# Layer 1 epilogue: sharing the output bias, residual add, squaring and the first half of the h2 split among GpSimd, ScalarE and VectorE

A Trainium2 kernel in raw Bass, reviewed for correctness before it was run.

## The reference

~~~python
import numpy as np
import jax
import jax.numpy as jnp
def _softmax(x, axis=-1):
    return jax.nn.softmax(x, axis=axis)
def _gelu(x):
    return jax.nn.gelu(x, approximate=True)
def _silu(x):
    return jax.nn.silu(x)
def _sigmoid(x):
    return jax.nn.sigmoid(x)
def _layernorm(x, axis=-1, eps=1e-05):
    m = jnp.mean(x, axis=axis, keepdims=True)
    v = jnp.var(x, axis=axis, keepdims=True)
    return (x - m) / jnp.sqrt(v + eps)
def _scatter_add(tgt, idx, src, axis=0):
    return tgt.at[idx].add(src)
def _segment_sum(src, seg, n):
    return jax.ops.segment_sum(src, seg, n)
kernel_name = 'mk_adj_resnorm_d2_adj_r2_51872e'
def setup_inputs(seed: int=0):
    np.random.seed(seed)
    _w = jnp.asarray
    def _rec_inputs():
        import jax
        import jax.numpy as jnp
        _gk = jax.random.key(seed)
        x = -0.000929 + 1 * jax.random.normal(jax.random.fold_in(_gk, 1), (8, 1024, 64), jnp.float32)
        _a = jax.random.bernoulli(jax.random.fold_in(_gk, 2), 0.00195312, (1024, 1024))
        _a = jnp.logical_or(_a, jnp.swapaxes(_a, -1, -2))
        _a = jnp.logical_or(_a, jnp.eye(1024, dtype=bool))
        _af = _a.astype(jnp.float32)
        adj = _af
        return (x, adj)
    x, adj = _rec_inputs()
    def _L0_gnn_setup():
        import jax, jax.numpy as jnp
        import numpy as np
        NEG = -1000000000.0
        key = jax.random.key(seed)
        ks = jax.random.split(key, 14)
        B, N, E, NF, NH = (8, 1024, 64, 64, 64)
        x = jax.random.normal(ks[0], (B, N, NF), dtype=jnp.float32)
        base = jax.nn.one_hot(jax.random.randint(ks[1], (N,), 0, E), E, dtype=jnp.float32)
        extra = (jax.random.uniform(ks[2], (N, E)) < 0.03).astype(jnp.float32)
        H = jnp.clip(base + extra, 0.0, 1.0)
        adj = (jax.random.uniform(ks[3], (N, N)) < 0.01).astype(jnp.float32)
        adj = jnp.clip(adj + jnp.eye(N, dtype=jnp.float32), 0.0, 1.0)
        s_in = 1.0 / np.sqrt(NF)
        s_h = 1.0 / np.sqrt(NH)
        W = jax.random.normal(ks[4], (NF, NH), dtype=jnp.float32) * s_in
        W_ind = jax.random.normal(ks[5], (NF, NH), dtype=jnp.float32) * s_in
        a_node = jax.random.normal(ks[6], (NH,), dtype=jnp.float32) * s_h
        a_gn = jax.random.normal(ks[7], (NH,), dtype=jnp.float32) * s_h
        a_ge = jax.random.normal(ks[8], (NH,), dtype=jnp.float32) * s_h
        fcW = jax.random.normal(ks[9], (NH, 2 * NH), dtype=jnp.float32) * s_h
        fcb = jnp.zeros((2 * NH,), dtype=jnp.float32)
        av = jax.random.normal(ks[10], (2 * NH,), dtype=jnp.float32) / np.sqrt(2 * NH)
        return {'x': x, 'H': H, 'adj': adj, 'nhid': NH, 'W': W, 'W_ind': W_ind, 'a_node': a_node, 'a_gn': a_gn, 'a_ge': a_ge, 'fcW': fcW, 'fcb': fcb, 'av': av}
    _L0_gnn_all = _L0_gnn_setup()
    _L0_gnn_in = {k: v for k, v in _L0_gnn_all.items() if k in ('H', 'W', 'W_ind', 'a_node', 'a_gn', 'a_ge', 'fcW', 'fcb', 'av')}
    del _L0_gnn_all
    def _L1_gnn_setup():
        import jax, jax.numpy as jnp
        import numpy as np
        NEG_INF = -1e+16
        def gat_layer(x, graph, W, b):
            h = x @ W
            s = jnp.einsum('bnd,bmd->bnm', h, h) * graph
            s = jnp.where(s == 0.0, NEG_INF, s)
            a = jax.nn.softmax(s, axis=2)
            return jnp.einsum('bnm,bmd->bnd', a, h) + b
        key = jax.random.key(seed)
        k1, k2, k3, k4, k5, k6 = jax.random.split(key, 6)
        B, N, C_IN, HID, HEADS, C_OUT = (16, 512, 64, 128, 8, 64)
        flow_x = jax.random.normal(k1, (B, N, C_IN), dtype=jnp.float32)
        graph = jax.random.randint(k2, (N, N), 0, 2).astype(jnp.float32)
        Wh = jax.random.normal(k3, (HEADS, C_IN, HID), dtype=jnp.float32)
        bh = jax.random.normal(k4, (HEADS, HID), dtype=jnp.float32)
        W_out = jax.random.normal(k5, (HID * HEADS, C_OUT), dtype=jnp.float32)
        b_out = jax.random.normal(k6, (C_OUT,), dtype=jnp.float32)
        return {'flow_x': flow_x, 'graph': graph, 'Wh': Wh, 'bh': bh, 'W_out': W_out, 'b_out': b_out}
    _L1_gnn_all = _L1_gnn_setup()
    _L1_gnn_in = {k: v for k, v in _L1_gnn_all.items() if k in ('Wh', 'bh', 'W_out', 'b_out')}
    del _L1_gnn_all
    return {'x': x, 'adj': adj, 'L0_gnn_H': _L0_gnn_in['H'], 'L0_gnn_W': _L0_gnn_in['W'], 'L0_gnn_W_ind': _L0_gnn_in['W_ind'], 'L0_gnn_a_node': _L0_gnn_in['a_node'], 'L0_gnn_a_gn': _L0_gnn_in['a_gn'], 'L0_gnn_a_ge': _L0_gnn_in['a_ge'], 'L0_gnn_fcW': _L0_gnn_in['fcW'], 'L0_gnn_fcb': _L0_gnn_in['fcb'], 'L0_gnn_av': _L0_gnn_in['av'], 'L1_gnn_Wh': _L1_gnn_in['Wh'], 'L1_gnn_bh': _L1_gnn_in['bh'], 'L1_gnn_W_out': _L1_gnn_in['W_out'], 'L1_gnn_b_out': _L1_gnn_in['b_out']}
def reference(x, adj, L0_gnn_H, L0_gnn_W, L0_gnn_W_ind, L0_gnn_a_node, L0_gnn_a_gn, L0_gnn_a_ge, L0_gnn_fcW, L0_gnn_fcb, L0_gnn_av, L1_gnn_Wh, L1_gnn_bh, L1_gnn_W_out, L1_gnn_b_out):
    import jax
    import jax.numpy as jnp
    def _L0_gnn_ref(x, H, adj, nhid, W, W_ind, a_node, a_gn, a_ge, fcW, fcb, av):
        import jax, jax.numpy as jnp
        import numpy as np
        NEG = -1000000000.0
        h = x @ W
        maskEN = H.T
        s = jax.nn.leaky_relu(h @ a_node, 0.2)
        logits = jnp.where(maskEN[None, :, :] > 0, s[:, None, :], NEG)
        alpha = jax.nn.softmax(logits, axis=-1)
        agg = jnp.einsum('ben,bnf->bef', alpha, h)
        beta = jax.nn.sigmoid((h @ a_gn)[:, None, :] + (agg @ a_ge)[:, :, None])
        all_he = beta[..., None] * h[:, None, :, :] + (1.0 - beta[..., None]) * agg[:, :, None, :]
        deg = jnp.maximum(adj.sum(-1), 1.0)[:, None]
        industry = jnp.einsum('nm,bmf->bnf', adj / deg, x @ W_ind)
        all_he = jax.nn.elu(all_he)
        he = jax.nn.elu(agg)
        def attn_scores(f):
            return jnp.tanh(f @ fcW + fcb) @ av
        se = attn_scores(he)
        logits2 = jnp.where(H[None, :, :] > 0, se[:, None, :], NEG)
        coefs1 = jax.nn.softmax(logits2, axis=-1)
        g = jnp.einsum('bne,benf->bnf', coefs1, all_he)
        pair = jnp.stack([industry, g], axis=2)
        coefs2 = jax.nn.softmax(attn_scores(pair), axis=-1)
        out = jnp.einsum('bnk,bnkf->bnf', coefs2, pair)
        return out
    def _L1_gnn_ref(flow_x, graph, Wh, bh, W_out, b_out):
        import jax, jax.numpy as jnp
        import numpy as np
        NEG_INF = -1e+16
        def gat_layer(x, graph, W, b):
            h = x @ W
            s = jnp.einsum('bnd,bmd->bnm', h, h) * graph
            s = jnp.where(s == 0.0, NEG_INF, s)
            a = jax.nn.softmax(s, axis=2)
            return jnp.einsum('bnm,bmd->bnd', a, h) + b
        heads = jax.vmap(lambda W, b: gat_layer(flow_x, graph, W, b))(Wh, bh)
        H, B, N, D = heads.shape
        cat = jnp.moveaxis(heads, 0, 2).reshape(B, N, H * D)
        x = jax.nn.leaky_relu(cat, negative_slope=0.01)
        out = gat_layer(x, graph, W_out, b_out)
        return jax.nn.leaky_relu(out, negative_slope=0.01)
    x = _layernorm(x + _L0_gnn_ref(x, L0_gnn_H, adj, 64, L0_gnn_W, L0_gnn_W_ind, L0_gnn_a_node, L0_gnn_a_gn, L0_gnn_a_ge, L0_gnn_fcW, L0_gnn_fcb, L0_gnn_av), axis=-1)
    x = _layernorm(x + _L1_gnn_ref(x, adj, L1_gnn_Wh, L1_gnn_bh, L1_gnn_W_out, L1_gnn_b_out), axis=-1)
    return x
_drawn_inputs = setup_inputs
def setup_inputs(seed=0):
    import zlib
    import numpy as np
    out = dict(_drawn_inputs(seed))
    spreads = {'L0_gnn_fcb': (0.0, 0.8)}
    factors = {'L0_gnn_a_ge': 3.797, 'L1_gnn_b_out': 7.49}
    for name, (base, spread) in spreads.items():
        noise = np.random.default_rng([zlib.crc32(name.encode()), seed]).standard_normal(out[name].shape)
        drawn = base * np.exp(spread * noise) if base else spread * noise
        out[name] = jnp.asarray(drawn.astype(out[name].dtype))
    for name, factor in factors.items():
        out[name] = (out[name] * factor).astype(out[name].dtype)
    return out
~~~

## The kernel before

This version passed the check below.

Parts that the change does not touch are left out, as marked.

~~~python
from contextlib import ExitStack
import concourse.bass as bass
from concourse import mybir
ALU = mybir.AluOpType
ACT = mybir.ActivationFunctionType
AX = mybir.AxisListType
F32 = mybir.dt.float32
F16 = mybir.dt.float16
BF16 = mybir.dt.bfloat16
P = 128
B, N, F = 8, 1024, 64
E = 64
NT = N // P
HEADS, HID = 8, 128
HALF = 512
K2 = E // 2
OFF = float(2 ** 53)
EPS = 1e-5
BIG = 3.0e38
class Net:
    pass
def setup(nc, g, s):
    with ExitStack() as ctx:
        def sb(name, shape, dt=F32):
            return ctx.enter_context(nc.sbuf_tensor(name, shape, dt))
        def sem(name):
            return ctx.enter_context(nc.semaphore(name))
        ps = ctx.enter_context(nc.psum_tensor("ps_setup", [P, 8, HALF], F32))
# ... lines 29 to 48 left out
        WEIGHTS = 15
# ... lines 50 to 181 left out
def layer0(nc, s):
    with ExitStack() as ctx:
        def sb(name, shape, dt=F32):
            return ctx.enter_context(nc.sbuf_tensor(name, shape, dt))
        def sem(name):
            return ctx.enter_context(nc.semaphore(name))
        ps = ctx.enter_context(nc.psum_tensor("ps_layer0", [P, 8, HALF], F32))
        def banks(a, rows=P):
            return ps[0:rows, a:a + 2, :].rearrange("p a n -> p (a n)")
        GATES, COEFS, SUMS, MISC = 0, 2, 4, 6
        BUFS, BUFS_W = 4, 8
        LAG_W, LAG_MERGE, LAG_SUM = 3, 4, 6
# ... lines 194 to 215 left out
        S = {n: sem("l0_" + n) for n in names}
        misc_full, misc_free = sem("l0_misc_full"), sem("l0_misc_free")
        PREP = "xT h2T s h2 alT agg q fc se p cT cbB".split()
        TAIL = "ind fg fi d oT".split()
        BOTH = "ind xT h2T s h2 alT agg q fg fc fi se d p oT cT cbB".split()
# ... lines 221 to 244 left out
        with nc.Block() as block:
# ... lines 246 to 276 left out
            def _(act):
                def slot(ph, k):
# ... lines 279 to 302 left out
                    if ph.prep:
# ... lines 304 to 339 left out
                        if k == 25:
                            full("cT")
                            nc.scalar.copy(cT[:, :], banks(MISC)).then_inc(misc_free, 1)
                        if k == 26:
                            act.wait_ge(misc_free, use["cT"] + 1)
                            nc.scalar.copy(cst[:, 1 - ph.par, :], cT[:, :]).then_inc(S["chi_rdy"], 1)
                in_order(act, slot)
            @block.vector
            def _(dve):
                def slot(ph, k):
                    b, use, i = ph.b, ph.use, K2 * ph.b + k
                    if ph.run:
# ... lines 352 to 354 left out
                        nc.vector.scalar_tensor_tensor(out=vb[:, k % BUFS, :], in0=h2T[:, ph.par, :], scalar=aggc[:, ph.par, k:k + 1],
                                                       in1=banks(GATES), op0=ALU.subtract, op1=ALU.mult).then_inc(gated, 1)
                    late = ph.lagging(k, LAG_W)
                    if late:
                        j, b_late, _ = late
                        dve.wait_ge(coef_ps, K2 * b_late + j + 1)
                        dve.wait_ge(added, K2 * b_late + j + 1)
                        nc.vector.tensor_tensor(rb[:, j % BUFS_W, :], rb[:, j % BUFS_W, :], banks(COEFS), ALU.mult).then_inc(weighted, 1)
                    if ph.prev and k == LAG_SUM - 1:
                        dve.wait_ge(summed, K2 * b)
                        nc.vector.scalar_tensor_tensor(out=gT[:, :], in0=banks(SUMS, F), scalar=-1.0, in1=glin[:, 1 - ph.par, :],
                                                       op0=ALU.add, op1=ALU.add).then_inc(S["gT_rdy"], 1)
                    if ph.tail:
                        finish(ph, k)
                    if ph.prep:
                        prepare(ph, k)
                def finish(ph, k):
                    b, use = ph.b, ph.use
                    if k == 17:
# ... lines 374 to 376 left out
                    if k == 22:
                        dve.wait_ge(misc_free, use["d"] + 1)
                        dve.wait_ge(S["df_rdy"], b)
                        nc.vector.scalar_tensor_tensor(out=sg[:, :], in0=sg[:, :], scalar=1.0, in1=iT[:, :], op0=ALU.add,
                                                       op1=ALU.mult).then_inc(S["dfs_rdy"], 1)
                    if k == 23:
                        dve.wait_ge(S["dfs_rdy"], b)
                        nc.vector.scalar_tensor_tensor(out=sg[:, :], in0=sg[:, :], scalar=0.5, in1=gT[:, :], op0=ALU.mult,
                                                       op1=ALU.add).then_inc(S["o_rdy"], 1)
                    if k == 24:
                        dve.wait_ge(misc_full, use["oT"] + 1)
                        rows = s.X[:, bass.ds((b - 1) * NT, NT), :]
                        nc.vector.tensor_tensor(rows, ps[:, MISC, :].rearrange("p (t f) -> p t f", t=NT), rows, ALU.add).then_inc(misc_free, 1)
                def prepare(ph, k):
                    b, use, nxt = ph.b, ph.use, 1 - ph.par
# ... lines 392 to 410 left out
                    if k == 12:
                        full("agg")
                        nc.vector.tensor_copy(aggc[0:F, nxt, :], ps[0:F, MISC + 1, 0:K2])
                        nc.vector.tensor_copy(aggc[F:P, nxt, :], ps[F:P, MISC + 1, K2:E]).then_inc(S["aggc_rdy"], 1)
                        nc.vector.tensor_copy(aggT[:, :, :], ps[0:F, MISC + 1, 0:E].unsqueeze(1).broadcast_to([F, 2, E])).then_inc(misc_free, 1)
                        step("aggc_rdy")
                        nc.vector.tensor_scalar(nagg[:, nxt, :], aggc[:, nxt, :], -1.0, None, ALU.mult)
                    if k == 13:
                        full("q")
                        nc.vector.tensor_copy(agg[:, :], ps[0:E, MISC + 1, 0:F])
                        nc.vector.tensor_scalar(qh[:, :], ps[:, MISC, 0:1], 0.5, None, ALU.mult).then_inc(misc_free, 1)
                    if k == 14:
                        step("e_rdy")
                        nc.vector.tensor_tensor(ur[:, :], aggT[:, 0, :], r64[:, :], ALU.add).then_inc(S["ur_rdy"], 1)
                        step("ur_rdy")
                        nc.vector.scalar_tensor_tensor(out=heT[:, :], in0=e64[:, :], scalar=-1.0, in1=ur[:, :], op0=ALU.add,
                                                       op1=ALU.add).then_inc(S["he_rdy"], 1)
                    if k == 18:
                        full("se")
                        nc.vector.tensor_tensor(l2[:, :, :], ps[:, MISC, 0:E].unsqueeze(1).broadcast_to([P, NT, E]), s.off[:, :, :],
                                                ALU.add).then_inc(misc_free, 1)
                        dve.wait_ge(misc_free, use["se"] + 1)
                        nc.vector.tensor_reduce(cmx[:, :], l2[:, :, :], AX.X, ALU.max).then_inc(S["l2m"], 1)
# ... lines 434 to 437 left out
                    if k == 24:
                        dve.wait_ge(misc_free, use["p"] + 1)
                        nc.vector.tensor_scalar(beta[:, :], beta[:, :], 0.5, 0.5, ALU.mult, ALU.add).then_inc(S["be_rdy"], 1)
                    if k == 20:
                        step("l2_exp")
                        nc.vector.tensor_reduce(csum[:, :], l2[:, :, :], AX.X, ALU.add).then_inc(S["l2s"], 1)
                        step("l2s")
                        nc.vector.reciprocal(crec[:, :], csum[:, :]).then_inc(S["l2r"], 1)
                        step("l2r")
                        nc.vector.tensor_tensor(cd[:, :, 0, :], l2[:, :, :], crec[:, :].unsqueeze(2).broadcast_to([P, NT, E]), ALU.mult)
                    if k == 21:
                        nc.vector.tensor_tensor(cd[:, :, 1, :], l2[:, :, :], crec[:, :].unsqueeze(2).broadcast_to([P, NT, E]),
                                                ALU.mult).then_inc(S["cd_rdy"], 1)
                    if k == 25:
                        step("bhi_rdy")
                        nc.vector.tensor_tensor(bst[F:P, nxt, :], beta[F:P, :], bst[F:P, nxt, :], ALU.subtract).then_inc(S["bst_rdy"], 1)
                    if k == 26:
                        dve.wait_ge(misc_free, use["cT"] + 1)
                        nc.vector.tensor_tensor(cb[:, :], cT[0:E, :], beta[0:E, :], ALU.mult).then_inc(S["cb_rdy"], 1)
                    if k == 29:
                        step("cb_rdy")
# ... lines 459 to 462 left out
                    if k == 28:
                        full("cbB")
                        nc.vector.tensor_tensor(glin[:, nxt, :], banks(MISC, F), h2T[0:F, nxt, :], ALU.mult).then_inc(misc_free, 1)
                in_order(dve, slot)
            @block.tensor
            def _(pe):
                def wide(bank, lhsT, rhs, start=True, stop=True, rows=P):
                    for half in range(2):
                        last = nc.tensor.matmul(ps[0:rows, bank + half, :], lhsT, rhs[:, half * HALF:(half + 1) * HALF],
# ... lines 472 to 475 left out
                def slot(ph, k):
# ... lines 477 to 492 left out
                    if late:
# ... lines 494 to 501 left out
                        if not merged_into(j + 1):
                            wide(SUMS, s.twice[:, :], rb[:, j % BUFS_W, :], start=(j == 0), stop=(j == K2 - 1), rows=F
                                 ).then_inc(summed, 2 if merged_into(j) else 1)
                    if ph.run and k == 8:
                        pe.wait_ge(S["cob_rdy"], b + 1)
# ... lines 507 to 517 left out
                def transposed(source):
                    for t in range(NT):
                        last = nc.tensor.transpose(ps[0:F, MISC + t // 4, (t % 4) * P:(t % 4 + 1) * P], source[:, t, :], s.ident[:, :])
                    last.then_inc(misc_full, 1)
                def finish(ph, k):
                    b = ph.b
                    if k == 0:
                        pe.wait_ge(S["mean_rdy"], 16 * b)
                        freed(ph, "ind")
                        wide(MISC, s.wind[:, :], mb[:, :], rows=F).then_inc(misc_full, 1)
                    if k == 16:
                        freed(ph, "fi")
# ... lines 530 to 547 left out
                def prepare(ph, k):
# ... lines 549 to 558 left out
                    if k == 5:
                        freed(ph, "s")
                        wide(MISC, s.anode[:, :], h2T[0:F, nxt, :], rows=E).then_inc(misc_full, 1)
                    if k == 7:
                        freed(ph, "h2")
# ... lines 564 to 600 left out
                    if k == 27:
                        step("cb_rdy")
                        freed(ph, "cbB")
                        wide(MISC, s.ones[0:E, 0:F], cb[:, :], rows=F).then_inc(misc_full, 1)
                in_order(pe, slot)
def norm(nc, s, name):
    with ExitStack() as ctx:
        def sb(n, shape, dt=F32):
            return ctx.enter_context(nc.sbuf_tensor(f"{name}_{n}", shape, dt))
        def sem(n):
            return ctx.enter_context(nc.semaphore(f"{name}_{n}"))
        T = B * NT
# ... lines 613 to 617 left out
        with nc.Block() as block:
            @block.vector
            def _(dve):
                nc.vector.tensor_reduce(mean[:, :], s.X[:, :, :], AX.X, ALU.add).then_inc(summed, 1)
                dve.wait_ge(summed, 1)
                nc.vector.tensor_scalar(mean[:, :], mean[:, :], 1.0 / F, None, ALU.mult).then_inc(meaned, 1)
                dve.wait_ge(meaned, 1)
                nc.vector.tensor_tensor(s.X[:, :, :], s.X[:, :, :], over_f(mean), ALU.subtract).then_inc(centred, 1)
                dve.wait_ge(squared, 1)
                nc.vector.tensor_reduce(var[:, :], sq[:, :, :], AX.X, ALU.add).then_inc(square_sum, 1)
                dve.wait_ge(square_sum, 1)
                nc.vector.tensor_scalar(var[:, :], var[:, :], 1.0 / F, EPS, ALU.mult, ALU.add).then_inc(shifted, 1)
                dve.wait_ge(rooted, 1)
                nc.vector.reciprocal(rec[:, :], root[:, :]).then_inc(inverted, 1)
                dve.wait_ge(inverted, 1)
                nc.vector.tensor_tensor(s.X[:, :, :], s.X[:, :, :], over_f(rec), ALU.mult).then_inc(normed, 1)
            @block.scalar
            def _(act):
# ... lines 636 to 639 left out
def layer1(nc, s, out):
    with ExitStack() as ctx:
        def sb(name, shape, dt=F32):
            return ctx.enter_context(nc.sbuf_tensor(name, shape, dt))
        def pb(name, shape, dt=F32):
            return ctx.enter_context(nc.psum_tensor(name, shape, dt))
        def sem(name):
            return ctx.enter_context(nc.semaphore(name))
# ... lines 648 to 674 left out
        h2_hi, y_out, o_bias, o_leak, out_added = (sem(n) for n in ("h2_hi", "y_out", "o_bias", "o_leak", "out_added"))
        def is_0(b):
            return isinstance(b, int) and b == 0
        def first_q(b):
# ... lines 679 to 685 left out
        USE_END = use_switch(B - 1) + 3
        def reused(i, buffers):
            return not (isinstance(i, int) and i < buffers)
        def in_order(eng, steps):
            def batch(b, after_out, has_next):
                q = first_q(b)
                steps.head_0(b, q, after_out)
# ... lines 693 to 707 left out
        with nc.Block() as block:
# ... lines 709 to 716 left out
            def _(pe):
# ... lines 718 to 759 left out
                def queries(h, half, use):
# ... lines 761 to 763 left out
                    nc.tensor.matmul(misc[:, :], gram, head[0].xh[:, cols], start=True, stop=False)
                    nc.tensor.matmul(misc[:, :], gram, head[0].xl[:, cols], start=False, stop=True).then_inc(misc_full, 1)
                def turn_z(n, use):
                    pe.wait_ge(z_split, n + 1)
# ... lines 768 to 790 left out
                def body(q, src, nxt, ready, prev, extra):
                    for t in range(NT):
# ... lines 793 to 800 left out
                        if t > 0:
                            if t == 1 and reused(q, 1):
                                pe.wait_ge(z_ready, q)
                            mix(q, src, t - 1)
                        elif prev is not None:
                            mix(q - 1, prev, NT - 1)
                class Steps:
                    def start(self):
# ... lines 809 to 814 left out
                        for t in range(3):
                            score(0, head[0], t)
                    def head_0(self, b, q, after_out):
                        use = use_base(b)
                        def extra(t):
# ... lines 820 to 894 left out
            def _(act):
# ... lines 896 to 902 left out
                def hi(q, t):
                    i = NT * q + t
                    act.wait_ge(exped, i + 1)
                    if reused(i, 4):
                        act.wait_ge(turned, i - 3)
                    nc.scalar.copy(ph[:, t % 4, :], pbuf[:, t % 4, :]).then_inc(hi_done, 1)
                def keep(q, t):
                    i = NT * q + t
                    act.wait_ge(turned, i + 1)
                    if reused(i, 2):
                        act.wait_ge(mixed, i - 1)
                    nc.scalar.copy(pt[:, t % 2, 0:N].bitcast(F32), ps_t[:, 0:HALF]).then_inc(kept_hi, 1)
                def keep_keys(src, c, use):
                    act.wait_ge(misc_full, use + 1)
                    nc.scalar.copy((src.xl if c else src.xh)[:, :].bitcast(F32), misc[:, :]).then_inc(misc_free, 1)
                def queries_hi(src, half, use):
                    act.wait_ge(misc_full, use + 1)
                    nc.scalar.copy(src.y[:, half * HALF:(half + 1) * HALF], misc[:, :]).then_inc(y_hi, 1)
                def keep_zT(use):
                    act.wait_ge(misc_full, use + 1)
                    nc.scalar.copy(zT[:, :].bitcast(F32), misc[:, :]).then_inc(misc_free, 1)
                def bias(h, half, use):
                    act.wait_ge(misc_full, use + 1)
                    act.nop(nofuse=True)
                    nc.scalar.activation(cv[:, half, :], misc[:, :], ACT.Identity, bias=s.bh[:, bass.ds(h, 1)]).then_inc(misc_free, 1)
                def queries_out(use):
                    act.wait_ge(misc_free, use)
                    nc.scalar.copy(output.y[0:F, :], output.xh[0:F, :])
                    nc.scalar.copy(output.y[F:P, :], output.xl[F:P, :]).then_inc(y_out, 1)
                def body(q, src, nxt, extra):
                    for t in range(NT):
                        u, of, v = (q, src, t + 2) if t + 2 < NT else (q + 1, nxt, t + 2 - NT)
                        if of is not None:
                            expo(u, of, v)
                        if t % 2 == 0:
                            keep(q, t)
                        if of is not None:
                            hi(u, v)
                        extra(t)
                def root(first, last):
                    act.wait_ge(n_shift, last)
                    part = var_all[:, first * NT:last * NT]
                    nc.scalar.activation(part, part, ACT.Sqrt).then_inc(n_root, 1)
                class Steps:
                    def start(self):
                        keep_keys(head[0], 0, 0)
                        keep_keys(head[0], 1, 1)
                        queries_hi(head[0], 0, 2)
                        queries_hi(head[0], 1, 3)
                        for t in range(2):
                            expo(0, head[0], t)
                            hi(0, t)
                    def head_0(self, b, q, after_out):
                        use = use_base(b)
                        def extra(t):
                            if is_0(b) and t in (1, 2):
                                queries_hi(head[1], t - 1, use + 3 + t)
                            if not is_0(b) and t in (0, 1):
                                queries_hi(head[1], t, use + t)
                        body(q, head[0], head[1], extra)
                    def head_h(self, b, q, h, par):
                        use = use_head(b, h)
                        def extra(t):
                            if t in (1, 2):
                                queries_hi(head[1 - par], t - 1, use + t - 1)
                            if t == 3:
                                keep_zT(use + 2)
                            if t in (5, 6):
                                bias(h - 1, t - 5, use + t - 2)
                        body(q, head[par], head[1 - par], extra)
                    def head_7(self, b, q):
                        use = use_head(b, 7)
# ... lines 975 to 1000 left out
                        use = use_switch(b)
                        keep_keys(head[0], 0, use)
                        keep_keys(head[0], 1, use + 1)
                        queries_hi(head[0], 0, use + 2)
                        queries_hi(head[0], 1, use + 3)
                        keep_zT(use + 4)
                        bias(7, 0, use + 5)
                        bias(7, 1, use + 6)
                        for t in range(2):
                            expo(q, head[0], t)
                            hi(q, t)
                    def end(self, q):
                        keep_keys(output, 0, USE_END + 1)
                        keep_keys(output, 1, USE_END + 2)
                        queries_out(USE_END + 3)
                        root(0, B - 1)
                        for t in range(2):
                            expo(q, output, t)
                            hi(q, t)
                        body(q, output, None, lambda t: None)
                        root(B - 1, B)
                in_order(act, Steps())
            @block.vector
            def _(dve):
                def mask(q, t):
                    i = NT * q + t
                    dve.wait_ge(scored, i + 1)
                    if reused(i, 4):
                        dve.wait_ge(exped, i - 3)
                    dve.nop(nofuse=True)
                    nc.vector.tensor_tensor_reduce(tb[:, t % 4, :], ps_s[:, t % 2, :], s.offgraph[:, t, :], -1.0, BIG, ALU.add,
                                                   ALU.min, nm[:, t % 4:t % 4 + 1]).then_inc(masked, 1)
                def keep(q, t):
# ... lines 1034 to 1038 left out
                    nc.vector.tensor_copy(pt[:, t % 2, 2 * start:2 * N].bitcast(F32), ps_t[:, start:N]).then_inc(kept_lo, 1)
                def queries_lo(b, h, half, src):
                    dve.wait_ge(y_hi, 16 * b + 2 * h + half + 1)
                    lo = src.y[F:P, half * HALF:(half + 1) * HALF]
                    nc.vector.tensor_tensor(lo, misc[F:P, :], lo, ALU.subtract).then_inc(misc_free, 1)
                def split_x(b):
                    rows, xs = s.X[:, bass.ds(b * NT, NT), :], head[0].xs
                    nc.vector.tensor_copy(xs[:, 0, :, :, :], rows.unsqueeze(2).broadcast_to([P, NT, 2, F])).then_inc(x_hi, 1)
                    dve.wait_ge(x_hi, b + 1)
                    for j in range(2):
                        last = nc.vector.tensor_tensor(xs[:, 1, :, j, :], rows, xs[:, 0, :, j, :], ALU.subtract)
                    last.then_inc(x_split, 1)
                def split_h2(b, use):
                    rows, xs = misc[:, :].rearrange("p (t f) -> p t f", t=NT), output.xs
                    dve.wait_ge(misc_full, use + 1)
                    nc.vector.tensor_copy(xs[:, 0, :, :, :], rows.unsqueeze(2).broadcast_to([P, NT, 2, F])).then_inc(h2_hi, 1)
                    dve.wait_ge(h2_hi, b + 1)
                    for j in range(2):
                        last = nc.vector.tensor_tensor(xs[:, 1, :, j, :], rows, xs[:, 0, :, j, :], ALU.subtract)
                    last.then_inc(misc_free, 1)
                def normalise(q, src):
                    dve.wait_ge(mixed, NT * q + NT)
                    nc.vector.reciprocal(rr[:, :], src.sums).then_inc(z_rec, 1)
                    dve.wait_ge(z_rec, q + 1)
                    nc.vector.tensor_tensor(zf[:, :, :], acc[:, :].rearrange("p (t f) -> p t f", t=NT),
                                            rr[:, :].unsqueeze(2).broadcast_to([P, NT, F]), ALU.mult).then_inc(z_ready, 1)
                def leak(n, h, half, use):
                    dve.wait_ge(misc_free, use + 1)
                    dve.wait_ge(cat_split, 2 * n + half + 1)
                    for to in (catf[:, half, :], cat_part(0, h, half)):
                        last = nc.vector.scalar_tensor_tensor(out=to, in0=cv[:, half, :], scalar=0.01, in1=cv[:, half, :],
                                                              op0=ALU.mult, op1=ALU.max)
                    last.then_inc(cat_ready, 1)
                def finish(b, q, part):
                    rows = s.X[:, bass.ds(b * NT, NT), :]
                    if part == 0:
                        normalise(q, output)
                        dve.wait_ge(z_ready, q + 1)
                        nc.vector.tensor_tensor(ob[:, :, :], zf[:, :, :], s.bout[:, :].unsqueeze(1).broadcast_to([P, NT, F]), ALU.add).then_inc(o_bias, 1)
                    if part == 1:
                        dve.wait_ge(o_bias, b + 1)
                        nc.vector.scalar_tensor_tensor(out=zf[:, :, :], in0=ob[:, :, :], scalar=0.01, in1=ob[:, :, :], op0=ALU.mult,
                                                       op1=ALU.max).then_inc(o_leak, 1)
                        dve.wait_ge(o_leak, b + 1)
                        nc.vector.tensor_tensor(ob[:, :, :], rows, zf[:, :, :], ALU.add).then_inc(out_added, 1)
                    if part == 2:
                        dve.wait_ge(out_added, b + 1)
                        nc.vector.tensor_reduce(mean[:, :], ob[:, :, :], AX.X, ALU.add).then_inc(n_sum, 1)
                        dve.wait_ge(n_sum, b + 1)
                        nc.vector.tensor_scalar(mean[:, :], mean[:, :], 1.0 / F, None, ALU.mult).then_inc(n_mean, 1)
                    if part == 3:
                        dve.wait_ge(n_mean, b + 1)
                        nc.vector.tensor_tensor(rows, ob[:, :, :], mean[:, :].unsqueeze(2).broadcast_to([P, NT, F]), ALU.subtract).then_inc(n_centred, 1)
                        dve.wait_ge(n_centred, b + 1)
                        nc.vector.tensor_tensor(zf[:, :, :], rows, rows, ALU.mult).then_inc(n_squared, 1)
                    if part == 4:
                        dve.wait_ge(n_squared, b + 1)
                        nc.vector.tensor_reduce(var[:, :], zf[:, :, :], AX.X, ALU.add).then_inc(n_var, 1)
                        dve.wait_ge(n_var, b + 1)
                        nc.vector.tensor_scalar(var_all[:, bass.ds(b * NT, NT)], var[:, :], 1.0 / F, EPS, ALU.mult, ALU.add).then_inc(n_shift, 1)
                def invert(first, last):
                    part = var_all[:, first * NT:last * NT]
                    dve.wait_ge(n_root, last - B + 2)
                    nc.vector.reciprocal(part, part).then_inc(n_inverse, 1)
                    dve.wait_ge(n_inverse, last - B + 2)
                def scale(b):
                    rows = s.X[:, b * NT:(b + 1) * NT, :]
                    nc.vector.tensor_tensor(rows, rows, var_all[:, b * NT:(b + 1) * NT].unsqueeze(2).broadcast_to([P, NT, F]),
                                            ALU.mult).then_inc(normed, 1)
                def body(q, src, nxt, extra):
                    for t in range(NT):
# ... lines 1110 to 1113 left out
                            mask(q + 1, t + 3 - NT)
                        extra(t)
                class Steps:
                    def start(self):
                        split_x(0)
                        queries_lo(0, 0, 0, head[0])
                        queries_lo(0, 0, 1, head[0])
                        for t in range(3):
                            mask(0, t)
                    def head_0(self, b, q, after_out):
                        use = use_base(b)
                        def extra(t):
                            if after_out and t < 5:
                                finish(b - 2, q - 1, t)
                            if is_0(b) and t in (1, 2):
                                queries_lo(b, 1, t - 1, head[1])
                            if not is_0(b) and t in (0, 1):
                                queries_lo(b, 1, t, head[1])
                            if not is_0(b) and t == 7:
                                split_h2(b - 1, use + 2)
                        body(q, head[0], True, extra)
                    def head_h(self, b, q, h, par):
                        use = use_head(b, h)
                        def extra(t):
                            if t == 0:
                                normalise(q - 1, head[1 - par])
                            if t in (1, 2):
                                queries_lo(b, h + 1, t - 1, head[1 - par])
                            if t in (5, 6):
                                leak(8 * b + h - 1, h - 1, t - 5, use + t - 2)
                        body(q, head[par], True, extra)
                    def head_7(self, b, q):
# ... lines 1146 to 1165 left out
                        use = use_switch(b)
                        normalise(q - 1, head[1])
                        split_x(b + 1)
                        queries_lo(b + 1, 0, 0, head[0])
                        queries_lo(b + 1, 0, 1, head[0])
                        for t in range(3):
                            mask(q, t)
                        leak(8 * b + 7, 7, 0, use + 5)
                        leak(8 * b + 7, 7, 1, use + 6)
                    def end(self, q):
                        for part in range(5):
                            finish(B - 2, q - 1, part)
                        split_h2(B - 1, USE_END)
                        for t in range(3):
                            mask(q, t)
                        def extra(t):
                            if t == 1:
                                invert(0, B - 1)
                            if t > 0:
                                scale(t - 1)
                        body(q, output, False, extra)
                        for part in range(5):
                            finish(B - 1, q, part)
                        invert(B - 1, B)
                        scale(B - 1)
                in_order(dve, Steps())
            @block.gpsimd
            def _(pool):
                def lo(q, t):
                    i = NT * q + t
                    if reused(i, 4):
                        pool.wait_ge(turned, i - 3)
                    pool.wait_ge(hi_done, i + 1)
                    nc.gpsimd.tensor_tensor(pl[:, t % 4, :], pbuf[:, t % 4, :], ph[:, t % 4, :], ALU.subtract).then_inc(lo_done, 1)
                def split_z(n, q):
                    pool.wait_ge(z_ready, q + 1)
                    pool.nop(nofuse=True)
                    nc.gpsimd.tensor_scalar(zs[:, :, 0, :], zf[:, :, :], 1.0, 0.0, ALU.mult, ALU.add).then_inc(z_hi, 1)
                    pool.wait_ge(z_hi, n + 1)
                    nc.gpsimd.tensor_tensor(zs[:, :, 1, :], zf[:, :, :], zs[:, :, 0, :], ALU.subtract).then_inc(z_split, 1)
                def split_cat(n, h, half):
                    pool.wait_ge(cat_ready, 2 * n + half + 1)
                    nc.gpsimd.tensor_tensor(cat_part(1, h, half), catf[:, half, :], cat_part(0, h, half), ALU.subtract).then_inc(cat_split, 1)
                def body(q, nxt, extra):
                    for t in range(NT):
                        if t + 2 < NT:
                            lo(q, t + 2)
                        elif nxt:
                            lo(q + 1, t + 2 - NT)
                        extra(t)
                class Steps:
                    def start(self):
                        pool.nop(nofuse=True).then_inc(cat_split, 2)
                        lo(0, 0)
                        lo(0, 1)
                    def head_0(self, b, q, after_out):
                        def extra(t):
                            if t == 0 and not is_0(b):
                                split_cat(8 * b - 1, 7, 1)
                        body(q, True, extra)
                    def head_h(self, b, q, h, par):
                        def extra(t):
                            if t == 1:
                                split_z(8 * b + h - 1, q - 1)
                            if t in (6, 7):
                                split_cat(8 * b + h - 1, h - 1, t - 6)
                        body(q, True, extra)
                    def head_7(self, b, q):
                        def extra(t):
                            if t == 1:
                                split_z(8 * b + 6, q - 1)
                            if t in (6, 7):
# ... lines 1238 to 1241 left out
                            if t == 1:
                                split_z(8 * b + 7, q - 1)
                            if t == 7:
                                split_cat(8 * b + 7, 7, 0)
                        body(q, has_next, extra)
                    def switch(self, b, q):
                        split_z(8 * b + 7, q - 1)
                        lo(q, 0)
                        lo(q, 1)
                        split_cat(8 * b + 7, 7, 0)
                    def end(self, q):
                        split_cat(8 * B - 1, 7, 1)
                        lo(q, 0)
                        lo(q, 1)
                        body(q, False, lambda t: None)
                in_order(pool, Steps())
def build(nc, g, out):
    with ExitStack() as ctx:
        def sb(name, shape, dt=F32):
            return ctx.enter_context(nc.sbuf_tensor(name, shape, dt))
        s = Net()
        s.X = sb("x_all", [P, B * NT, F])
        s.meanT, s.wind = sb("neighbours_meanT", [P, B // 2, N]), sb("w_ind", [F, F])
        s.offgraph = sb("off_graph", [P, NT, N], BF16)
        s.ident, s.ident16, s.ones = sb("ident", [P, P]), sb("ident16", [P, P], F16), sb("ones", [P, F])
        s.twice, s.pick = sb("twice", [P, F]), sb("pick_edge", [P, K2, 2, F], F16)
        s.w2, s.fcw, s.fcb = sb("w_twice", [F, P]), sb("fcw", [F, P]), sb("fcb", [P, 1])
        s.anode, s.agn, s.age = sb("a_node", [F, E]), sb("a_gn", [F, P]), sb("a_ge", [F, 1])
# ... lines 1270 to 1279 left out
_INS = {"x": "x", "adj": "adj", "L0_gnn_H": "H", "L0_gnn_W": "W", "L0_gnn_W_ind": "W_ind", "L0_gnn_a_node": "a_node",
        "L0_gnn_a_gn": "a_gn", "L0_gnn_a_ge": "a_ge", "L0_gnn_fcW": "fcW", "L0_gnn_fcb": "fcb", "L0_gnn_av": "av",
        "L1_gnn_Wh": "Wh", "L1_gnn_bh": "bh", "L1_gnn_W_out": "W_out", "L1_gnn_b_out": "b_out"}
def kernel(**inputs):
# ... lines 1284 to 1289 left out
    for name, short in _INS.items():
        a = _np.ascontiguousarray(inputs[name])
        arrays[f"in_{name}"] = a
        g.__dict__[short] = nc.dram_tensor(f"in_{name}", a.shape, _mybir.dt.from_np(a.dtype), kind="ExternalInput").ap()
    out = nc.dram_tensor("out", (B, N, F), F32, kind="ExternalOutput").ap()
# ... lines 1295 to 1298 left out
~~~

## The change

The change takes work off VectorE in the output epilogue of layer 1. GpSimd now does the bias add and the residual add into `ob`. ScalarE now squares the centred rows into `zf` and writes the high half of `output.xs` from `misc`. The existing semaphores `o_bias`, `o_leak`, `out_added`, `n_centred`, `n_squared` and `h2_hi` carry new cross-engine hand-offs, and the epilogue parts are spread over steps 0, 2, 4, 5 and 6 of `head_0` so that each engine has time to answer.

~~~diff
--- before.py
+++ after.py
@@ -938,8 +938,16 @@
                             keep(q, t)
                         if of is not None:
                             hi(u, v)
                         extra(t)
+                def h2_first(b, use):
+                    act.wait_ge(misc_full, use + 1)
+                    nc.scalar.copy(output.xs[:, 0, :, :, :], misc[:, :].rearrange("p (t f) -> p t f", t=NT).unsqueeze(2).broadcast_to([P, NT, 2, F])
+                                   ).then_inc(h2_hi, 1)
+                def square(b):
+                    act.wait_ge(n_centred, b + 1)
+                    act.nop(nofuse=True)
+                    nc.scalar.activation(zf[:, :, :], s.X[:, bass.ds(b * NT, NT), :], ACT.Square).then_inc(n_squared, 1)
                 def root(first, last):
                     act.wait_ge(n_shift, last)
                     part = var_all[:, first * NT:last * NT]
                     nc.scalar.activation(part, part, ACT.Sqrt).then_inc(n_root, 1)
@@ -958,8 +966,12 @@
                             if is_0(b) and t in (1, 2):
                                 queries_hi(head[1], t - 1, use + 3 + t)
                             if not is_0(b) and t in (0, 1):
                                 queries_hi(head[1], t, use + t)
+                            if after_out and t == 5:
+                                square(b - 2)
+                            if not is_0(b) and t == 6:
+                                h2_first(b - 1, use + 2)
                         body(q, head[0], head[1], extra)
                     def head_h(self, b, q, h, par):
                         use = use_head(b, h)
                         def extra(t):
@@ -1009,16 +1021,19 @@
                         for t in range(2):
                             expo(q, head[0], t)
                             hi(q, t)
                     def end(self, q):
+                        h2_first(B - 1, USE_END)
                         keep_keys(output, 0, USE_END + 1)
                         keep_keys(output, 1, USE_END + 2)
                         queries_out(USE_END + 3)
+                        square(B - 2)
                         root(0, B - 1)
                         for t in range(2):
                             expo(q, output, t)
                             hi(q, t)
                         body(q, output, None, lambda t: None)
+                        square(B - 1)
                         root(B - 1, B)
                 in_order(act, Steps())
             @block.vector
             def _(dve):
@@ -1047,12 +1062,10 @@
                     dve.wait_ge(x_hi, b + 1)
                     for j in range(2):
                         last = nc.vector.tensor_tensor(xs[:, 1, :, j, :], rows, xs[:, 0, :, j, :], ALU.subtract)
                     last.then_inc(x_split, 1)
-                def split_h2(b, use):
+                def split_h2(b):
                     rows, xs = misc[:, :].rearrange("p (t f) -> p t f", t=NT), output.xs
-                    dve.wait_ge(misc_full, use + 1)
-                    nc.vector.tensor_copy(xs[:, 0, :, :, :], rows.unsqueeze(2).broadcast_to([P, NT, 2, F])).then_inc(h2_hi, 1)
                     dve.wait_ge(h2_hi, b + 1)
                     for j in range(2):
                         last = nc.vector.tensor_tensor(xs[:, 1, :, j, :], rows, xs[:, 0, :, j, :], ALU.subtract)
                     last.then_inc(misc_free, 1)
@@ -1072,26 +1085,20 @@
                 def finish(b, q, part):
                     rows = s.X[:, bass.ds(b * NT, NT), :]
                     if part == 0:
                         normalise(q, output)
-                        dve.wait_ge(z_ready, q + 1)
-                        nc.vector.tensor_tensor(ob[:, :, :], zf[:, :, :], s.bout[:, :].unsqueeze(1).broadcast_to([P, NT, F]), ALU.add).then_inc(o_bias, 1)
                     if part == 1:
                         dve.wait_ge(o_bias, b + 1)
                         nc.vector.scalar_tensor_tensor(out=zf[:, :, :], in0=ob[:, :, :], scalar=0.01, in1=ob[:, :, :], op0=ALU.mult,
                                                        op1=ALU.max).then_inc(o_leak, 1)
-                        dve.wait_ge(o_leak, b + 1)
-                        nc.vector.tensor_tensor(ob[:, :, :], rows, zf[:, :, :], ALU.add).then_inc(out_added, 1)
                     if part == 2:
                         dve.wait_ge(out_added, b + 1)
                         nc.vector.tensor_reduce(mean[:, :], ob[:, :, :], AX.X, ALU.add).then_inc(n_sum, 1)
                         dve.wait_ge(n_sum, b + 1)
                         nc.vector.tensor_scalar(mean[:, :], mean[:, :], 1.0 / F, None, ALU.mult).then_inc(n_mean, 1)
                     if part == 3:
                         dve.wait_ge(n_mean, b + 1)
                         nc.vector.tensor_tensor(rows, ob[:, :, :], mean[:, :].unsqueeze(2).broadcast_to([P, NT, F]), ALU.subtract).then_inc(n_centred, 1)
-                        dve.wait_ge(n_centred, b + 1)
-                        nc.vector.tensor_tensor(zf[:, :, :], rows, rows, ALU.mult).then_inc(n_squared, 1)
                     if part == 4:
                         dve.wait_ge(n_squared, b + 1)
                         nc.vector.tensor_reduce(var[:, :], zf[:, :, :], AX.X, ALU.add).then_inc(n_var, 1)
                         dve.wait_ge(n_var, b + 1)
@@ -1122,16 +1129,16 @@
                             mask(0, t)
                     def head_0(self, b, q, after_out):
                         use = use_base(b)
                         def extra(t):
-                            if after_out and t < 5:
-                                finish(b - 2, q - 1, t)
+                            if after_out and t in (0, 2, 4, 5, 6):
+                                finish(b - 2, q - 1, (0, 2, 4, 5, 6).index(t))
                             if is_0(b) and t in (1, 2):
                                 queries_lo(b, 1, t - 1, head[1])
                             if not is_0(b) and t in (0, 1):
                                 queries_lo(b, 1, t, head[1])
                             if not is_0(b) and t == 7:
-                                split_h2(b - 1, use + 2)
+                                split_h2(b - 1)
                         body(q, head[0], True, extra)
                     def head_h(self, b, q, h, par):
                         use = use_head(b, h)
                         def extra(t):
@@ -1174,9 +1181,9 @@
                         leak(8 * b + 7, 7, 1, use + 6)
                     def end(self, q):
                         for part in range(5):
                             finish(B - 2, q - 1, part)
-                        split_h2(B - 1, USE_END)
+                        split_h2(B - 1)
                         for t in range(3):
                             mask(q, t)
                         def extra(t):
                             if t == 1:
@@ -1202,8 +1209,15 @@
                     pool.nop(nofuse=True)
                     nc.gpsimd.tensor_scalar(zs[:, :, 0, :], zf[:, :, :], 1.0, 0.0, ALU.mult, ALU.add).then_inc(z_hi, 1)
                     pool.wait_ge(z_hi, n + 1)
                     nc.gpsimd.tensor_tensor(zs[:, :, 1, :], zf[:, :, :], zs[:, :, 0, :], ALU.subtract).then_inc(z_split, 1)
+                def finish(b, q, part):
+                    if part == 0:
+                        pool.wait_ge(z_ready, q + 1)
+                        nc.gpsimd.tensor_tensor(ob[:, :, :], zf[:, :, :], s.bout[:, :].unsqueeze(1).broadcast_to([P, NT, F]), ALU.add).then_inc(o_bias, 1)
+                    else:
+                        pool.wait_ge(o_leak, b + 1)
+                        nc.gpsimd.tensor_tensor(ob[:, :, :], s.X[:, bass.ds(b * NT, NT), :], zf[:, :, :], ALU.add).then_inc(out_added, 1)
                 def split_cat(n, h, half):
                     pool.wait_ge(cat_ready, 2 * n + half + 1)
                     nc.gpsimd.tensor_tensor(cat_part(1, h, half), catf[:, half, :], cat_part(0, h, half), ALU.subtract).then_inc(cat_split, 1)
                 def body(q, nxt, extra):
@@ -1221,8 +1235,10 @@
                     def head_0(self, b, q, after_out):
                         def extra(t):
                             if t == 0 and not is_0(b):
                                 split_cat(8 * b - 1, 7, 1)
+                            if t in (1, 3) and after_out:
+                                finish(b - 2, q - 1, t // 2)
                         body(q, True, extra)
                     def head_h(self, b, q, h, par):
                         def extra(t):
                             if t == 1:
@@ -1250,11 +1266,15 @@
                         lo(q, 1)
                         split_cat(8 * b + 7, 7, 0)
                     def end(self, q):
                         split_cat(8 * B - 1, 7, 1)
+                        finish(B - 2, q - 1, 0)
+                        finish(B - 2, q - 1, 1)
                         lo(q, 0)
                         lo(q, 1)
                         body(q, False, lambda t: None)
+                        finish(B - 1, q, 0)
+                        finish(B - 1, q, 1)
                 in_order(pool, Steps())
 def build(nc, g, out):
     with ExitStack() as ctx:
         def sb(name, shape, dt=F32):
~~~

## The check

The check is the build for the chip, then a run in the instruction-level simulator with its race detector on. The run must end, and the outputs must be finite and agree with the reference within bounds. The ways it can end:

A. it passes
B. a data race: two accesses to the same memory (SBUF, PSUM or DRAM) that nothing orders, a PSUM bank conflict among them
C. a semaphore race: a wait that different increments can meet, or an increment or clear that is not ordered with a wait and can change what the wait sees
D. deadlock or hang: instructions wait on each other for ever, whether the build finds the cycle, the simulator stops, or the run times out
E. NaN or inf turns up in an output or on the way
F. wrong values: finite, but they differ from the reference by more than the check allows
G. a read of memory that was never written or still holds another tile's data, or an access out of bounds
H. the build refuses the kernel: no space, an operand or instruction that the hardware rules do not allow, or a check of the builder such as low-precision accumulation
I. the chip stops the program with an error

## The review, before the run

The riskiest aspect is program order. Steps that used to run back to back on VectorE now wait on engines that have queues of their own. There are two sites: `head_0` inside the batches, and `end`.

**Data hand-offs**
- `ob`: GpSimd writes it after `z_ready`, and VectorE reads it after `o_bias`. GpSimd rewrites it after `o_leak`, and VectorE reads it after `out_added`. Reuse by the next batch is safe: the last VectorE read increments `n_centred`, ScalarE answers with `n_squared`, VectorE waits for that in part 4, and only later raises the next `z_ready`.
- `zf`: normalise, GpSimd read, leaky write, GpSimd read, Square write and reduce each have a semaphore between them. The dropped `z_ready` wait on VectorE is covered, because `o_bias` follows GpSimd's own wait on it.
- `s.X` rows: GpSimd's read precedes `out_added`, and VectorE centres after that. ScalarE reads after `n_centred`.
- `output.xs[:, 0]` and `misc`: `h2_first` waits `misc_full` at `use + 1`, as the old copy did. VectorE subtracts after `h2_hi`, and one `misc_free` increment still follows both reads. No PSUM bank overlap arises.
- Increments per batch on `o_bias`, `out_added`, `n_squared` and `h2_hi` remain one each, with one engine incrementing each.
- Shapes and values: the ScalarE copy uses the same three free dimensions as the old VectorE copy. Square equals rows times rows. No GpSimd operand is in PSUM.

**`head_0` ordering**
- The chain is VectorE step 0, GpSimd 1, VectorE 2, GpSimd 3, VectorE 4 and 5, ScalarE 5, VectorE 6.
- Each engine's `mask`, `expo`, `hi` and `lo` work of a step precedes its `extra(t)`, and the lookahead is 2 to 3 tiles. VectorE step 5 needs `exped` only up to tile 4 of this pass, and ScalarE has passed tile 7 before it calls `square`.
- `h2_first` at step 6 leaves TensorE enough `hi` and `keep` results to reach step 7. No cycle shows here.

**`end` ordering, with B = 8**
- VectorE runs `for part in range(5): finish(B - 2, q - 1, part)` and then `split_h2(B - 1)`. Part 4 has `dve.wait_ge(n_squared, b + 1)` with b = 6, so it needs 7.
- The `head_0` calls give `square(b - 2)` for b = 2 to 7, which is squares 0 to 5, so `n_squared` stands at 6. The seventh increment is `square(B - 2)` in ScalarE's `end`.
- ScalarE's `end` order is `h2_first(B - 1, USE_END)`, `keep_keys(output, 0, USE_END + 1)`, `keep_keys(output, 1, USE_END + 2)`, `queries_out(USE_END + 3)`, then `square(B - 2)`.
- `h2_first` can finish, since it needs only the h2 matmul. The first `keep_keys` then waits `misc_full >= USE_END + 2`, which is TensorE's turned output keys in the same `misc` tile.
- TensorE may not overwrite `misc` until use `USE_END` is freed, and the only increment for that use is `last.then_inc(misc_free, 1)` in `split_h2`. The key turns also read the split in `output.xs`. TensorE's lines are hidden, but the old version passed with race detection, so that wait must exist.
- VectorE reaches `split_h2` only after part 4.

This closes a cycle. VectorE part 4 waits for ScalarE `square(6)`, which sits behind ScalarE `keep_keys`. That waits for TensorE's key turn, which waits for VectorE's `split_h2`, which sits behind part 4. Before the change VectorE made its own `n_squared`, so the loop was open. No other engine increments `n_squared`, and a queue cannot skip ahead. Calling `square(B - 2)` before the first `keep_keys` would break the cycle, as would `split_h2` ahead of the last parts.

The place that deserves the least trust is the position of `square(B - 2)` in ScalarE's `end`. All batches should run, and the stall comes in the tail.

Chances: A 3%, B 2%, C 1%, D 91%, E 0%, F 1%, G 0%, H 2%, I 0%.

Forecast: D.

## The result

The version deadlocked.

~~~text
DeadlockException: Deadlock detected!
simulate(): machine quiescent with 46 timeline(s) still parked — deadlock:
  core 0 I-14781: parked on DeviceAcquire { device: Engine { engine: PE, component: WAIT_STAGE }, role: OTHER, parts: DeviceParts { mask: 65535, mode: 0 } }
  core 0 I-14781: parked on SemWait { wait: SyncWait { sync_type: semaphore, id: 191, ant_name: Some("misc_free"), wait_mode: sem_ge_imm, wait_value: Some(358), wait_reg: None }, receive_overhead_ns: 29 }
  core 0 I-14782: parked on DeviceAcquire { device: Engine { engine: PE, component: WAIT_STAGE }, role: OTHER, parts: DeviceParts { mask: 65535, mode: 0 } }
  core 0 I-14783: parked on DeviceAcquire { device: Engine { engine: PE, component: WAIT_STAGE }, role: OTHER, parts: DeviceParts { mask: 65535, mode: 0 } }
  core 0 I-14784: parked on DeviceAcquire { device: Engine { engine: PE, component: WAIT_STAGE }, role: OTHER, parts: DeviceParts { mask: 65535, mode: 0 } }
  core 0 I-14785: parked on DeviceAcquire { device: Engine { engine: PE, component: WAIT_STAGE }, role: OTHER, parts: DeviceParts { mask: 65535, mode: 0 } }
  core 0 I-14786: parked on DeviceAcquire { device: Engine { engine: PE, component: WAIT_STAGE }, role: OTHER, parts: DeviceParts { mask: 65535, mode: 0 } }
  core 0 I-14787: parked on DeviceAcquire { device: Engine { engine: PE, component: WAIT_STAGE }, role: OTHER, parts: DeviceParts { mask: 65535, mode: 0 } }
  core 0 I-14788: parked on DeviceAcquire { device: Engine { engine: PE, component: WAIT_STAGE }, role: OTHER, parts: DeviceParts { mask: 65535, mode: 0 } }
  core 0 I-17
~~~

## The repair

A later version passed the same check. Against the failing version:

~~~diff
--- before.py
+++ after.py
@@ -1017,22 +1017,22 @@
                         queries_hi(head[0], 1, use + 3)
                         keep_zT(use + 4)
                         bias(7, 0, use + 5)
                         bias(7, 1, use + 6)
                         for t in range(2):
                             expo(q, head[0], t)
                             hi(q, t)
                     def end(self, q):
                         h2_first(B - 1, USE_END)
+                        square(B - 2)
                         keep_keys(output, 0, USE_END + 1)
                         keep_keys(output, 1, USE_END + 2)
                         queries_out(USE_END + 3)
-                        square(B - 2)
                         root(0, B - 1)
                         for t in range(2):
                             expo(q, output, t)
                             hi(q, t)
                         body(q, output, None, lambda t: None)
                         square(B - 1)
                         root(B - 1, B)
                 in_order(act, Steps())
             @block.vector
~~~

## Which parts matter

Each of these was run through the same check:

- only the part of the repair at lines 1026 to 1026 (from `keep_keys(output, 0, USE_END + 1)`) of the failing version: failed with a data race ("RaceCondition: Single-core race (core 0) / WRITE(l1_z) without proper synchronization with prior op READ(l1_z) which is DVE instruction #3150, but this WRITE is only synchronized with DVE instructions through #3149. / Prior Instruction I-19475 : DVE TensorReduce wait:S[out_squared]>=8 out=[dt.float32@l1_var_set:[[8, 128], [1, 8]]] in=[dt.float32@l1_z_set:[[512, 128], [64, 8], [1, 64]]] op=AluOpType.add axis=AxisListType.X  update:S[out_var]++1")
- only the part of the repair at lines 1029 to 1029 (from `square(B - 2)`) of the failing version: deadlocked, as before

## Why

The fault is the position of `square(B - 2)` in ScalarE's `end`, set against VectorE's order in its own `end`. With B = 8, four orders matter.

- VectorE runs `for part in range(5): finish(B - 2, q - 1, part)` and then `split_h2(B - 1)`. Part 4 has `dve.wait_ge(n_squared, b + 1)` with b = 6, so it needs 7.
- Only ScalarE increments `n_squared` after the change. The `head_0` calls `square(b - 2)` run for b = 2 to 7 and give six increments. The seventh is `square(B - 2)` in `end`.
- ScalarE's `end` runs `h2_first`, `keep_keys(output, 0, USE_END + 1)`, `keep_keys(output, 1, USE_END + 2)`, `queries_out(USE_END + 3)` and only then `square(B - 2)`. The first `keep_keys` waits for `misc_full` at `USE_END + 2`, which is TensorE's first key result.
- TensorE writes that result into `misc` after the h2 rows there are released. The release is `last.then_inc(misc_free, 1)` in `split_h2`.

So VectorE stands at part 4, with `split_h2` behind it, and waits for `square(B - 2)`. ScalarE stands at `keep_keys`, with `square(B - 2)` behind it, and waits for TensorE. TensorE waits for `misc_free`, which VectorE would raise in `split_h2`. The printed message shows the TensorE link: I-14781 is parked on `misc_free` with `wait_value: Some(358)`, and later TensorE instructions queue behind it.

The number 358 fits the h2 release. Take 46 uses of `misc` for batch 0 and 45 for each of batches 1 to 6, so batch 7 starts at 316. Its 2 + 3 + 30 + 3 uses before the switch give 354, so `USE_END` would be 357 and 358 would be `USE_END + 1`. This assumes three uses in `head_7` and two for the output keys. Those lines and `use_switch` are left out, so it is agreement and not proof.

Before the change VectorE squared the centred rows into `zf` itself, so part 4 did not depend on ScalarE. In `head_0` the new order is sound: ScalarE calls `square(b - 2)` at step 5 and `h2_first` at step 6, ahead of the output keys made from that h2.

The repair moves `square(B - 2)` between `h2_first` and the first `keep_keys`. `square` itself then waits for `n_centred` at 7, behind an `h2_first` that waits for the h2 matmul. `n_centred` comes from part 3, which VectorE reaches after TensorE's `mixed` and GpSimd's two adds, with no wait on ScalarE in parts 0 to 3. Part 4 passes, `split_h2` releases `misc`, TensorE turns the keys, and `keep_keys` can proceed. This cures the cycle.

Both halves of the move are needed. Deleting the late call alone still deadlocked: it leaves `n_squared` at 6 with no earlier call. Adding the early call alone got past the deadlock but left two calls of `square(B - 2)`. They bring `n_squared` to 8, so the part 4 of `finish(B - 1, q, part)` that waits for 8 can pass before `square(B - 1)` has written. The race report agrees: the reduce waiting `S[out_squared]>=8` reads `l1_z`, and a later write to it is ordered only through the preceding VectorE instruction, #3149. That the reported write is `square(B - 1)`, and that `out_squared` and `l1_z` are `n_squared` and `zf`, are inferences from the waits and operands.

The GpSimd adds, the ScalarE copy in `h2_first` and the new `head_0` spacing are untouched by the repair. The printed message is cut off, so the ScalarE and VectorE waits are read from the code and not seen in it.

## On a chip

The chip would hang too. The cycle is made of semaphore waits that in-order ScalarE and VectorE queues cannot step around, and the Trainium skill's page "Debugging Trainium Hangs" lists an unsatisfiable set of semaphore waits as a cause of kernel hangs. No chip run is shown.

## The review in hindsight

The review named the right letter and the right cycle. The deciding step was counting `n_squared` over both call sites: "squares 0 to 5, so `n_squared` stands at 6", then placing the seventh increment behind `keep_keys` and `split_h2` behind part 4. Treating `end` as a site of its own mattered, because `head_0` has the safe order.

TensorE's wait was inferred: "the old version passed with race detection, so that wait must exist". The message later showed TensorE parked on `misc_free`, which agrees with the inference. Its first remedy, calling `square(B - 2)` before the first `keep_keys`, is the repair that passed. Its second, `split_h2` ahead of the last parts, is not run.

## What to carry to other kernels

When a step moves from one engine to another, a same-engine order becomes a cross-engine wait, so check at every call site what stands ahead of the new producer in its queue. Count the semaphore's increments at each site, and follow what the producer's queue waits for until it ends or returns to the consumer. Prologue and epilogue code needs its own trace, because an order that is safe in the loop body can be reversed there. Move a counted call and do not copy it: the extra increment here let a later wait pass early and produced a data race.
